# A change to a kernel

A Trainium2 kernel in raw Bass. Each change is traced through the code before it is run; then its result is given, and at the end why.

## The inputs

From the reference program:

~~~python
kernel_name = 'mk_conv_preact_d1_conv_nchw384_r2_1af4f1'
_drawn_inputs = setup_inputs
def setup_inputs(seed: int=0):
    np.random.seed(seed)
    _w = jnp.asarray
    def _rec_inputs():
        import jax
        import jax.numpy as jnp
        _gk = jax.random.key(seed)
        x = -0.0003483 + 1 * jax.random.normal(jax.random.fold_in(_gk, 1), (16, 192, 48, 48), jnp.float32)
        return x
    x = _rec_inputs()
    def _L0_conv_setup():
        import jax, jax.numpy as jnp
        import numpy as np
        EPS = 1e-12
        key = jax.random.key(seed)
        k1, k2, k3 = jax.random.split(key, 3)
        b, c, H, W = (16, 192, 48, 48)
        heads = 8
        x = jax.random.normal(k1, (b, c, H, W), dtype=jnp.float32)
        w_qkv = jax.random.normal(k2, (c, 3 * c), dtype=jnp.float32) / np.sqrt(c)
        temperature = jnp.ones((1, heads, 1, 1), dtype=jnp.float32)
        w_out = jax.random.normal(k3, (c, c), dtype=jnp.float32) / np.sqrt(c)
        b_out = jnp.zeros((c,), dtype=jnp.float32)
        return {'x': x, 'w_qkv': w_qkv, 'temperature': temperature, 'w_out': w_out, 'b_out': b_out}
    _L0_conv_all = _L0_conv_setup()
    _L0_conv_in = {k: v for k, v in _L0_conv_all.items() if k in ('w_qkv', 'temperature', 'w_out', 'b_out')}
    del _L0_conv_all
    return {'x': x, 'L0_conv_w_qkv': _L0_conv_in['w_qkv'], 'L0_conv_temperature': _L0_conv_in['temperature'], 'L0_conv_w_out': _L0_conv_in['w_out'], 'L0_conv_b_out': _L0_conv_in['b_out']}
def setup_inputs(seed=0):
    import zlib
    import numpy as np
    out = dict(_drawn_inputs(seed))
    spreads = {'L0_conv_temperature': (1.0, 0.2), 'L0_conv_b_out': (0.0, 0.1)}
    factors = {}
    for name, (base, spread) in spreads.items():
        noise = np.random.default_rng([zlib.crc32(name.encode()), seed]).standard_normal(out[name].shape)
        drawn = base * np.exp(spread * noise) if base else spread * noise
        out[name] = jnp.asarray(drawn.astype(out[name].dtype))
    for name, factor in factors.items():
        out[name] = (out[name] * factor).astype(out[name].dtype)
    return out
~~~

## The kernel

This version passes the check below. Parts that the changes do not touch are left out, as marked.

~~~python
from contextlib import ExitStack
import numpy as np
import concourse.bass as bass
from concourse import mybir
ALU = mybir.AluOpType
ACT = mybir.ActivationFunctionType
F32 = mybir.dt.float32
F16 = mybir.dt.float16
BF16 = mybir.dt.bfloat16
AX_X = mybir.AxisListType.X
P = 128
HEADS = 8
CG = 6
GN_EPS = 1e-5
NORM_EPS = 1e-12
NX = 3
TOK_RING = 3
GN_COL = 400
X_SCALE = 1 / 8
M_SCALE = 8.0
W_SCALE = 16.0
A_SCALE = 16.0
NORM_FACTOR = W_SCALE * X_SCALE ** 2
LOGIT_FACTOR = NORM_FACTOR / (W_SCALE ** 2 * X_SCALE ** 2)
M_EVAC = M_SCALE / (W_SCALE ** 2 * A_SCALE)
G_C, G_HL, G_B = 192, 256, 448
def slot_is_vector(j):
    return j % 3 == 2
def preact_attention(nc, x, w_qkv, temperature, w_out, b_out, ident, groups, headmask, out):
    B, C, H, W = x.shape
    N = H * W
    D = C // HEADS
    C1 = C - P
    PAIRS = B // 2
    SLOTS = N // P
    HC = C // 2
    NH = HEADS // 2
    HALF = N // 2
    TILE = 3 * N
    BLOCKS = [(c, min(512, N - c)) for c in range(0, N, 512)]
    NB = len(BLOCKS)
    OUTS = [(t, c, w) for t in (0, 2, 1) for c, w in BLOCKS]
    NO = len(OUTS)
    NV = sum(slot_is_vector(j) for j in range(SLOTS))
    NA = SLOTS - NV
    CHUNKS = [(t, hf) for hf in (0, 1) for t in (0, 2, 1)]
    NC_ = len(CHUNKS)
    assert C == 192 and N % P == 0 and (2 * NO) % 2 == 0 and SLOTS % 6 == 0 and PAIRS % 2 == 0
    x_d = x.rearrange("b c h w -> b c (h w)")
    o_d = out.rearrange("b c h w -> b c (h w)")
    with ExitStack() as ctx:
        def sb(name, shape, dt=F32):
            return ctx.enter_context(nc.sbuf_tensor(name, shape, dt))
        def sem(name):
            return ctx.enter_context(nc.semaphore(name))
        x_sb = sb("x_sb", [P, NX * TILE])
        h_sb = sb("h_sb", [P, 2, 3, N], F16)
        l_sb = sb("l_sb", [P, 2, 3, N], F16)
        xn = sb("xn", [P, 2, HALF])
        tok = sb("tok", [P, TOK_RING, 2, 384], F16)
        w0 = sb("w0", [P, 3 * C])
        w1 = sb("w1", [P, 3 * C])
# ... lines 63 to 79 left out
        bias = sb("bias", [P, 3])
# ... lines 81 to 96 left out
        pf = sb("pf", [P, 3, 2 * C])
        ph = sb("ph", [P, 3, 2 * C], F16)
        pl = sb("pl", [P, 3, 2 * C], F16)
# ... lines 100 to 121 left out
        g_ps = ctx.enter_context(nc.psum_tensor("g_ps", [P, 2, 512], F32))
        s_ps = ctx.enter_context(nc.psum_tensor("s_ps", [P, 2, 512], F32))
        t_ps = ctx.enter_context(nc.psum_tensor("t_ps", [P, 2, 1024], F16))
        o_ps = ctx.enter_context(nc.psum_tensor("o_ps", [P, 2, 512], F32))
# ... lines 126 to 131 left out
        stored = [sem(f"stored{t}") for t in range(3)]
# ... lines 133 to 138 left out
        h_ok = sem("h_ok")
        xn_ok = sem("xn_ok")
        l_ok = sem("l_ok")
# ... lines 142 to 155 left out
        ph_ok = sem("ph_ok")
        pl_ok = sem("pl_ok")
# ... lines 158 to 177 left out
        out_mm = sem("out_mm")
        out_ok = sem("out_ok")
        STAT, GVAR, NORM, SOFT, ATTN = 6, 4, 2, 5, 5
        def need(eng, s, value):
            if not isinstance(value, int) or value > 0:
                eng.wait_ge(s, value)
        class Chain:
            def __init__(self, eng, s, base, length):
                self.eng, self.s, self.base, self.length, self.n = eng, s, base, length, 0
            def then(self, ins):
                ins.then_inc(self.s, 1)
                self.n += 1
                assert self.n <= self.length
                if self.n < self.length:
                    self.eng.wait_ge(self.s, self.base + self.n)
        def xcol(q, t, c, n):
            return x_sb[:, bass.ds((q % NX) * TILE + t * N + c, n)]
        def for_pairs(eng, step):
            step(-1)
            with eng.Fori(0, PAIRS // 2 - 1, 1) as i:
                for off in (0, 1):
                    step(2 * i + off, off, i)
            step(PAIRS - 2)
            step(PAIRS - 1)
        block = ctx.enter_context(nc.Block())
        @block.sync
        def _(sp):
            def fixed(v):
                return v if isinstance(v, int) else sp.snap(v)
            def ends(q):
                at, image = [fixed((q % NX) * TILE + t * N) for t in range(3)], [fixed(2 * q + b) for b in (0, 1)]
                def tile(dram, t):
                    rows = [(slice(0, P), slice(0, P), t // 2)] if t != 1 else \
                        [(slice(C1 * b, C1 * b + C1), slice(P, C), b) for b in (0, 1)]
                    return [(x_sb[part, bass.ds(at[t], N)],
                             dram[bass.ds(image[b], 1), chan, :].rearrange("o c n -> (o c) n")) for part, chan, b in rows]
                return tile
            def load(tile, par, t):
                for chip, dram in tile(x_d, t):
                    sp.dma_start(chip, dram).then_inc(x_in[t][par], 16)
            def store(tile, t):
                for chip, dram in tile(o_d, t):
                    sp.dma_start(dram, chip).then_inc(stored[t], 16)
            def step(p, par, more):
                out_tile, done = ends(p), {t: fixed(p * NO + (k + 1) * NB) for k, t in enumerate((0, 2, 1))}
                in_tile, landed = ends(p + NX), {t: fixed((p + 1) * (32 if t == 1 else 16)) for t in range(3)}
                for t_out, t_in in ((0, None), (2, 0), (1, 2), (None, 1)):
                    if t_out is not None:
                        sp.wait_ge(out_ok, done[t_out])
                        store(out_tile, t_out)
                    if t_in is not None and more:
                        sp.wait_ge(stored[t_in], landed[t_in])
                        load(in_tile, 1 - par, t_in)
            for q in range(NX):
                if q == 2:
                    sp.wait_ge(bn_done, 3)
                for t in (0, 2, 1):
                    load(ends(q), q % 2, t)
            with sp.Fori(0, (PAIRS - NX) // 2, 1) as i:
                for off in (0, 1):
                    step(2 * i + off, off, True)
            for p in range((PAIRS - NX) // 2 * 2, PAIRS):
                step(p, p % 2, p + NX < PAIRS)
            for t in range(3):
                sp.wait_ge(stored[t], PAIRS * (32 if t == 1 else 16))
        @block.gpsimd
        def _(pool):
            def split(q, par, cs):
                for c in cs:
                    t, hf = CHUNKS[c]
                    pool.wait_ge(h_ok, q * NC_ + c + 1)
                    pool.wait_ge(xn_ok, q * NC_ + c + 1)
                    if c == 0:
                        need(pool, out_mm, (q - 1) * NO)
                    nc.gpsimd.tensor_tensor(l_sb[:, par, t, hf * HALF:hf * HALF + HALF], xn[:, c % 2, :],
                                            h_sb[:, par, t, hf * HALF:hf * HALF + HALF], ALU.subtract).then_inc(l_ok, 1)
            def group_power(q):
                pool.wait_ge(var_ok, q + 1)
                nc.gpsimd.tensor_tensor(grs[:, :], gvar[:, :], minus_half[:, :].to_broadcast([P, 3]), ALU.pow
                                        ).then_inc(grs_ok, 1)
            def norm_power(q):
                pool.wait_ge(n8_ok, q + 1)
                nc.gpsimd.tensor_tensor(r8[:, :], n8[:, :], minus_half[0:HC, :].to_broadcast([HC, 8]), ALU.pow
                                        ).then_inc(r8_ok, 1)
            def low_products(q):
                for k in range(3):
                    pool.wait_ge(ph_ok, 3 * q + k + 1)
                    nc.gpsimd.tensor_tensor(pl[:, k, :], pf[:, k, :], ph[:, k, :], ALU.subtract).then_inc(pl_ok, 1)
            def step(p, par=None, half=None):
                first = isinstance(p, int) and p < 0
                par = p % 2 if isinstance(p, int) else par
                if first:
                    group_power(0)
                    split(0, 0, range(NC_))
                more, norm_next = (not isinstance(p, int) or p + k < PAIRS for k in (1, 2))
                if norm_next:
                    group_power(p + 2)
                if more:
                    low_products(p + 1)
                if norm_next:
                    split(p + 2, par, range(2))
                if more:
                    norm_power(p + 1)
                if norm_next:
                    split(p + 2, par, range(2, NC_))
            pool.wait_ge(fills, 1)
            for_pairs(pool, step)
        @block.scalar
        def _(act):
            act.dma_start(st_grp, groups).then_inc(c_in, 16)
            act.dma_start(st_id, ident).then_inc(c_in, 16)
            act.dma_start(w0[:, :], w_qkv[0:P, :]).then_inc(c_in, 16)
            act.dma_start(w1[0:C1, :], w_qkv[P:C, :]).then_inc(c_in, 16)
            act.dma_start(w1[C1:P, :], w_qkv[P:C, :]).then_inc(c_in, 16)
            act.dma_start(mask[:, :], headmask).then_inc(c_in, 16)
            act.dma_start(st_wo, w_out.rearrange("(j p) c -> p j c", j=2)).then_inc(c_in, 16)
            with nc.allow_non_contiguous_dma(reason="biases and temperatures, once"):
                act.dma_start(bias[:, 0:1], b_out[0:P].rearrange("(p o) -> p o", o=1)).then_inc(c_in, 16)
                act.dma_start(bias[0:C1, 1:2], b_out[P:C].rearrange("(p o) -> p o", o=1)).then_inc(c_in, 16)
                act.dma_start(bias[C1:P, 1:2], b_out[P:C].rearrange("(p o) -> p o", o=1)).then_inc(c_in, 16)
                t_d = temperature.rearrange("a (j g) b c -> (a b c g) j", j=2)
                for g in range(NH):
                    act.dma_start(tmp2[g * D:g * D + D, :], t_d[g:g + 1, :].to_broadcast([D, 2])).then_inc(c_in, 16)
            def split(q, par, cs):
                for c in cs:
                    t, hf = CHUNKS[c]
                    if c == 0:
                        act.wait_ge(norm, (q + 1) * NORM)
                        need(act, out_mm, (q - 1) * NO)
                        if isinstance(q, int) and q == 0:
                            act.wait_ge(set_v, 2)
                    need(act, l_ok, q * NC_ + c - 1)
                    src = xcol(q, t, hf * HALF, HALF)
                    nc.scalar.activation(xn[:, c % 2, :], src, ACT.Identity,
                                         bias=rb[:, 1, t:t + 1], scale=rb[:, 0, t:t + 1]).then_inc(xn_ok, 1)
                    nc.scalar.activation(h_sb[:, par, t, hf * HALF:hf * HALF + HALF], src, ACT.Identity,
                                         bias=rb[:, 1, t:t + 1], scale=rb[:, 0, t:t + 1]).then_inc(h_ok, 1)
            def to_tok(q, j):
                act.wait_ge(tr_mm, q * SLOTS + j + 1)
                need(act, gram_mm, q * SLOTS + j + 1 - TOK_RING)
                nc.scalar.copy(tok[:, j % TOK_RING, :, :].rearrange("p b n -> p (b n)"), t_ps[:, j % 2, 0:768]
                               ).then_inc(tok_a, 1)
            def spread_norms(q):
                act.wait_ge(rq_mm, q + 1)
                nc.scalar.copy(rq[:, :, :].rearrange("p a c -> p (a c)"), s_ps[0:HC, 0, 0:4 * HC]).then_inc(rq_ok, 1)
            def exp(q):
                act.wait_ge(soft, (q + 1) * SOFT)
                nc.scalar.activation(ez[:, :, :], lz[:, :, :], ACT.Exp).then_inc(exp_ok, 1)
            def high_v(q):
                for b in (0, 1):
                    act.wait_ge(v_mm, 2 * q + b + 1)
                    nc.scalar.copy(vh[:, b, :], s_ps[0:HC, b, 0:2 * C]).then_inc(vh_ok, 1)
            def high_m(q):
                act.wait_ge(fills, 1)
                act.wait_ge(m_mm, 2 * q + 1)
                nc.scalar.mul(mh0[:, :, :].rearrange("p b c -> p (b c)"), s_ps[:, 0, 0:2 * C], M_EVAC).then_inc(mh_ok, 1)
                act.wait_ge(m_mm, 2 * q + 2)
                m1 = mh1[:, :, :].rearrange("p t c -> p (t c)")
                nc.scalar.mul(m1[0:C1, 0:C], s_ps[0:C1, 1, 0:C], M_EVAC)
                nc.scalar.mul(m1[C1:P, C:2 * C], s_ps[C1:P, 1, 0:C], M_EVAC).then_inc(mh_ok, 1)
            def small_gram(q):
                act.wait_ge(gram_mm, (q + 1) * SLOTS)
                for b in (0, 1):
                    nc.scalar.copy(e16[:, b, :], g_ps[:, b, G_C:512]).then_inc(e_ok, 1)
            def high_gram(q):
                for b in (0, 1):
                    act.wait_ge(gfull, 2 * q + b + 1)
                    nc.scalar.copy(q16[:, b, 0, :], g_ps[:, b, 0:256]).then_inc(gh_ok, 1)
            def high_t(q, k):
                src = g_ps[:, k, :] if k < 2 else s_ps[:, 0, :]
                act.wait_ge(t_mm, 3 * q + k + 1)
                nc.scalar.copy(tq[:, k, 0, :], src[:, 0:C]).then_inc(th_ok, 1)
            def high_p(q, k):
                act.wait_ge(pf_ok, 3 * q + k + 1)
                nc.scalar.copy(ph[:, k, :], pf[:, k, :]).then_inc(ph_ok, 1)
            LATE = 2
            def step(p, par=None, half=None):
                first = isinstance(p, int) and p < 0
                loop = not isinstance(p, int)
                par = p % 2 if not loop else par
                if first:
                    split(0, 0, range(NC_))
                gram, small = loop or p + 1 < PAIRS, not first
                late = {1: NC_ - 2, 4: NC_ - 1}
                for j in range(SLOTS):
                    if gram and not slot_is_vector(j):
                        to_tok(p + 1, j)
                    if gram and not first and j in late:
                        split(p + 1, 1 - par, [late[j]])
                    if small and j == 1:
                        spread_norms(p)
                    if small and j == 5:
                        exp(p)
                    if small and j == 10:
                        high_v(p)
                    if small and j == 13:
                        high_m(p)
                if gram:
                    small_gram(p + 1)
                    high_gram(p + 1)
                    high_t(p + 1, 0)
                    for k in (1, 2):
                        high_t(p + 1, k)
                        high_p(p + 1, k - 1)
                    high_p(p + 1, 2)
                if loop or p + 2 < PAIRS:
                    split(p + 2, par, range(NC_ - LATE))
            for_pairs(act, step)
        @block.vector
        def _(dve):
            V = nc.vector
# ... lines 389 to 416 left out
            dve.wait_ge(fills, 1)
            def low(dst, src, hi):
                return V.scalar_tensor_tensor(out=dst, in0=src, scalar=W_SCALE, in1=hi, op0=ALU.mult, op1=ALU.subtract)
            low(wl0[:, :], w0[:, qk], wh0[:, :])
# ... lines 421 to 427 left out
            wv_ps = s_ps[0:HC, 0, 0:2 * C].rearrange("p (j c) -> p j c", j=2)
            V.tensor_scalar(wvh[:, :, :], wv_ps, W_SCALE, None, ALU.mult).then_inc(set_v, 1)
            dve.wait_ge(set_v, 3)
            low(wvl[:, :, :], wv_ps, wvh[:, :, :]).then_inc(set_v, 1)
            def piece(q, par, half, k):
                t, (c, w) = (0, 2, 1)[k // NB], BLOCKS[k % NB]
                if k % NB == 0:
                    dve.wait_ge(x_in[t][par], (half + 1) * (32 if t == 1 else 16))
                ins = V.bn_stats(bnst[:, t, 6 * (k % NB):6 * (k % NB) + 6], xcol(q, t, c, w))
                if k % NB == NB - 1:
                    ins.then_inc(bn_done, 1)
            def channel_stats(q):
                dve.wait_ge(bn_done, 3 * q + 3)
                V.memset(msq[:, :], 0.0)
# ... lines 442 to 462 left out
            def scale_shift(q):
                dve.wait_ge(grs_ok, q + 1)
                need(dve, h_ok, q * NC_)
                ch = Chain(dve, norm, q * NORM, NORM)
                ch.then(V.tensor_scalar(rb[:, 0, :], grs[:, :], X_SCALE, None, ALU.mult))
                ch.then(V.scalar_tensor_tensor(out=rb[:, 1, :], in0=gsum[:, :, 0], scalar=-1.0, in1=rb[:, 0, :],
                                               op0=ALU.mult, op1=ALU.mult))
            def to_tok(q, j):
                dve.wait_ge(tr_mm, q * SLOTS + j + 1)
                need(dve, gram_mm, q * SLOTS + j + 1 - TOK_RING)
                V.tensor_copy(tok[:, j % TOK_RING, :, :].rearrange("p b n -> p (b n)"), t_ps[:, j % 2, 0:768]
                              ).then_inc(tok_v, 1)
            def norms(q):
                dve.wait_ge(nrm_mm, q + 1)
                V.tensor_scalar(n8[:, :], s_ps[0:HC, 0, 0:8], NORM_EPS ** 2 * NORM_FACTOR, None, ALU.max
                                ).then_inc(n8_ok, 1)
            def diagonals(q):
                dve.wait_ge(r8_ok, q + 1)
                V.tensor_tensor(dq[:, :, :], r8[:, 4:8].unsqueeze(2).to_broadcast([HC, 4, HC]),
                                id32[:, :].unsqueeze(1).to_broadcast([HC, 4, HC]), ALU.mult).then_inc(dq_ok, 1)
                V.tensor_tensor(rk[:, :], r8[:, 0:4], temp4[:, :], ALU.mult).then_inc(rk_ok, 1)
# ... lines 484 to 513 left out
            def low_v(q):
                for b in (0, 1):
                    dve.wait_ge(vh_ok, 2 * q + b + 1)
                    V.tensor_tensor(vl[:, b, :], s_ps[0:HC, b, 0:2 * C], vh[:, b, :], ALU.subtract).then_inc(vl_ok, 1)
            def low_m(q):
# ... lines 519 to 526 left out
                lowm(l1[C1:P, C:2 * C], s_ps[C1:P, 1, 0:C], h1[C1:P, C:2 * C]).then_inc(ml_ok, 1)
            def low_gram(q):
                for b in (0, 1):
                    dve.wait_ge(gh_ok, 2 * q + b + 1)
                    V.tensor_tensor(q16[:, b, 1, :], g_ps[:, b, 0:256], q16[:, b, 0, :], ALU.subtract
                                    ).then_inc(gl_ok, 1)
            def z_copy(q):
                dve.wait_ge(z_mm, q + 1)
                V.tensor_copy(z16[:, :, :].rearrange("p b c -> p (b c)"), z_ps).then_inc(z_ok, 1)
            def low_t(q, k):
                src = g_ps[:, k, :] if k < 2 else s_ps[:, 0, :]
                dve.wait_ge(th_ok, 3 * q + k + 1)
                w = (w0 if k < 2 else w1)[:, qk]
                V.tensor_tensor(pf[:, k, :], src[:, 0:2 * C], w, ALU.mult).then_inc(pf_ok, 1)
                V.tensor_tensor(tq[:, k, 1, :], src[:, 0:C], tq[:, k, 0, :], ALU.subtract).then_inc(tl_ok, 1)
            def result(q, par, n):
                t, c, w = OUTS[n]
                dve.wait_ge(out_mm, q * NO + n + 1)
                xs = xcol(q, t, c, w)
                V.scalar_tensor_tensor(out=xs, in0=o_ps[:, (par + n) % 2, 0:w], scalar=bias[:, t:t + 1], in1=xs,
                                       op0=ALU.add, op1=ALU.add).then_inc(out_ok, 1)
            def step(p, par=None, half=None):
                first = isinstance(p, int) and p < 0
                loop = not isinstance(p, int)
                if not loop:
                    par, half = p % 2, p // 2
                if first:
                    for k in range(3 * NB):
                        piece(0, 0, 0, k)
                    channel_stats(0)
                    group_variance(0)
                    scale_shift(0)
                gram, small, norm_next = loop or p + 1 < PAIRS, not first, loop or p + 2 < PAIRS
                pieces = list(range(3 * NB)) if norm_next else []
                if small:
                    diagonals(p)
                for j in range(SLOTS):
                    if gram and slot_is_vector(j):
                        to_tok(p + 1, j)
                    if small and j == 2:
                        softmax_in(p)
                    if small and j == 5:
                        softmax_out(p)
                    if small and j == 11:
                        low_v(p)
                    if small and j == 14:
                        low_m(p)
                    if j >= 6 and pieces:
                        piece(p + 2, par, half + 1, pieces.pop(0))
                for n in range(NO):
                    if small:
                        result(p, par, n)
                    if gram and n == 1:
                        low_gram(p + 1)
                    if pieces:
                        piece(p + 2, par, half + 1, pieces.pop(0))
                    if gram and n == 3:
                        z_copy(p + 1)
                    if norm_next and n == 4:
                        channel_stats(p + 2)
                    if norm_next and n == 6:
                        group_variance(p + 2)
                    if norm_next and n == 7:
                        scale_shift(p + 2)
                    if gram and n == 10:
                        norms(p + 1)
                    if gram and n in (5, 7, 8):
                        low_t(p + 1, {5: 0, 7: 1, 8: 2}[n])
            for_pairs(dve, step)
        @block.tensor
        def _(pe):
            def mm(dst, lhs, rhs, start, stop=False):
                return nc.tensor.matmul(dst, lhs, rhs, start=start, stop=stop, skip_group_check=True)
            pe.wait_ge(c_in, 16 * (10 + NH))
            for j in (0, 1):
                cols = slice(2 * C + HC * j, 2 * C + HC * j + HC)
                nc.tensor.transpose(s_ps[0:HC, 0, C * j:C * j + P], w0[:, cols], st_id)
                last = nc.tensor.transpose(s_ps[0:HC, 0, C * j + P:C * j + C], w1[0:C1, cols], st_id[0:C1, 0:C1])
            last.then_inc(wv_tr, 1)
            def group_sums(q):
                pe.wait_ge(stat, (q + 1) * STAT)
                for dst, srcs in ((0, ((0, 0), (1, 4))), (1, ((1, 1), (0, 2), (2, 3))), (2, ((2, 0), (1, 5)))):
                    for k, (src, g) in enumerate(srcs):
                        last = mm(s_ps[:, 1, GN_COL + 6 * dst:GN_COL + 6 * dst + 6], grp[:, g, :],
                                  parts[:, :, src, :], k == 0, k == len(srcs) - 1)
                last.then_inc(gn_mm, 1)
            def transposes(q, par, j):
                if j < 2:
                    need(pe, tok_v, q * NV)
                    need(pe, tok_a, q * NA)
                elif slot_is_vector(j - 2):
                    pe.wait_ge(tok_v, q * NV + (j - 2) // 3 + 1)
                else:
                    pe.wait_ge(tok_a, q * NA + (j - 2) - (j - 1) // 3 + 1)
                if j == 0:
                    pe.wait_ge(h_ok, q * NC_ + 3)
                    pe.wait_ge(l_ok, q * NC_ + 3)
                if j * P == HALF:
                    pe.wait_ge(h_ok, q * NC_ + 6)
                    pe.wait_ge(l_ok, q * NC_ + 6)
                bank = t_ps[:, j % 2, 0:768].rearrange("p (b n) -> p b n", b=2)
                px = slice(P * j, P * j + P)
                for b in (0, 1):
                    nc.tensor.transpose(bank[:, b, 0:P], h_sb[:, par, 2 * b, px], id16[:, :])
                    nc.tensor.transpose(bank[:, b, 256:384], l_sb[:, par, 2 * b, px], id16[:, :])
                nc.tensor.transpose(bank[:, :, P:P + C1], h_sb[:, par, 1, px], id16[:, :])
                nc.tensor.transpose(bank[:, :, P + C1:P + 2 * C1], l_sb[:, par, 1, px], id16[:, :]).then_inc(tr_mm, 1)
            def gram(q, j):
                if slot_is_vector(j):
                    pe.wait_ge(tok_v, q * NV + j // 3 + 1)
                else:
                    pe.wait_ge(tok_a, q * NA + j - (j + 1) // 3 + 1)
                if j == 0:
                    need(pe, tl_ok, 3 * q)
# ... lines 641 to 659 left out
            def gram_weights(q, ready):
                z = z16
                if not ready:
                    pe.wait_ge(gl_ok, 2 * q + 2)
                else:
                    pe.wait_ge(z_ok, q + 1)
                for b in (0, 1):
                    dst = g_ps[:, b, 0:2 * C]
                    hi, lo = (q16[:, b, i, 0:P] for i in (0, 1))
                    if not ready:
                        mm(dst, hi, wh0[:, :], True)
                        mm(dst, hi, wl0[:, :], False)
                        mm(dst, lo, wh0[:, :], False)
                    else:
                        mm(dst, z[:, b, 0:P], wh1[:, :], False)
                        mm(dst, z[:, b, 0:P], wl1[:, :], False, True).then_inc(t_mm, 1)
                if not ready:
                    need(pe, ml_ok, 2 * q)
                for k in (range(3, 5) if ready else range(3)):
                    for b in (0, 1):
                        dst = s_ps[C1 * b:C1 * b + C1, 0, 0:2 * C]
                        hi, lo = (q16[:, b, i, P:C] for i in (0, 1))
                        lhs, rhs = ((hi, wh0), (hi, wl0), (lo, wh0), (z[:, b, P:C], wh1), (z[:, b, P:C], wl1))[k]
                        last = mm(dst, lhs, rhs[:, :], k == 0, k == 4)
                if ready:
                    last.then_inc(t_mm, 1)
                    return
                for b in (0, 1):
                    for i in (0, 1):
                        rows = slice(C1 * i, C1 * i + C1)
                        nc.tensor.transpose(z_ps[rows, C * b:C * b + P], q16[:, b, i, P:C], id16[:, :])
                        last = nc.tensor.transpose(z_ps[rows, C * b + P:C * b + C], q16[0:C1, b, i, C:256],
                                                   id16[0:C1, 0:C1])
                last.then_inc(z_mm, 1)
# ... lines 694 to 715 left out
            def spread_norms(q):
                pe.wait_ge(dq_ok, q + 1)
                mm(s_ps[0:HC, 0, 0:4 * HC], mask[:, :], dq[:, :, :].rearrange("p a c -> p (a c)"), True, True
                   ).then_inc(rq_mm, 1)
# ... lines 720 to 729 left out
            def folded_weights(q):
                pe.wait_ge(vl_ok, 2 * q + 2)
                for b in (0, 1):
                    for j in (0, 1):
# ... lines 734 to 744 left out
                                      wo[:, j, P * b:P * b + C], j == 0 and k == 0, j == 1 and k == 2)
                last.then_inc(m_mm, 1)
            def result(q, par, n):
                t, c, w = OUTS[n]
                if n == 0:
                    pe.wait_ge(ml_ok, 2 * q + 2)
                if n >= 2:
                    pe.wait_ge(out_ok, q * NO + n - 1)
                dst = o_ps[:, (par + n) % 2, 0:w]
                h, l = (a[:, par, :, c:c + w] for a in (h_sb, l_sb))
                if t != 1:
                    b = t // 2
                    mm(dst, mh0[:, b, 0:P], h[:, t, :], True)
                    mm(dst, mh0[:, b, 0:P], l[:, t, :], False)
                    mm(dst, mh1[:, t, :], h[:, 1, :], False)
                    mm(dst, mh1[:, t, :], l[:, 1, :], False)
                    mm(dst, ml0[:, b, 0:P], h[:, t, :], False)
                    mm(dst, ml1[:, t, :], h[:, 1, :], False, True).then_inc(out_mm, 1)
                else:
                    mm(dst, mh1[:, 1, :], h[:, 1, :], True)
                    mm(dst, mh1[:, 1, :], l[:, 1, :], False)
                    mm(dst, ml1[:, 1, :], h[:, 1, :], False)
                    for k, (m, a) in enumerate(((mh0, h), (mh0, l), (ml0, h))):
                        for b in (0, 1):
                            last = mm(dst[C1 * b:C1 * b + C1, :], m[:, b, P:C], a[:, 2 * b, :], False, k == 2)
                    last.then_inc(out_mm, 1)
            def step(p, par=None, half=None):
                first = isinstance(p, int) and p < 0
                loop = not isinstance(p, int)
                par = p % 2 if not loop else par
                if first:
                    pe.wait_ge(set_v, 4)
                    pe.wait_ge(fills, 1)
                    group_sums(0)
                more, small, norm_next = loop or p + 1 < PAIRS, not first, loop or p + 2 < PAIRS
                if more:
                    transposes(p + 1, 1 - par, 0)
                    transposes(p + 1, 1 - par, 1)
                for j in range(SLOTS):
                    if more:
                        gram(p + 1, j)
                        if j + 2 < SLOTS:
                            transposes(p + 1, 1 - par, j + 2)
                    if small and j == 0:
                        spread_norms(p)
                    if small and j == 8:
                        attn_values(p)
                    if small and j == 11:
                        folded_weights(p)
                for n in range(NO):
                    if small:
                        result(p, par, n)
                    if more and n == 0:
                        finish_gram(p + 1)
                    if more and n == 2:
                        gram_weights(p + 1, False)
                    if more and n == 4:
                        gram_weights(p + 1, True)
                    if norm_next and n == 5:
                        group_sums(p + 2)
                    if more and n == 9:
                        norms_and_scores(p + 1)
            for_pairs(pe, step)
def constants():
    C, C1 = 192, 64
    channel = [np.arange(P), P + np.arange(P) % C1, np.arange(P)]
    image = [np.zeros(P, int), np.arange(P) // C1, np.ones(P, int)]
    grp = np.zeros((P, 6, P), np.float32)
    for n, (src, dst) in enumerate(((0, 0), (1, 1), (0, 1), (2, 1), (1, 0), (1, 2))):
# ... lines 814 to 818 left out
_INS = ['x', 'L0_conv_w_qkv', 'L0_conv_temperature', 'L0_conv_w_out', 'L0_conv_b_out']
_OUTS = [((16, 192, 48, 48), 'float32')]
def kernel(**inputs):
# ... lines 822 to 829 left out
    for name, a in given.items():
        arrays[f"in_{name}_dram"] = a
        args.append(nc.dram_tensor(f"in_{name}_dram", a.shape, _mybir.dt.from_np(a.dtype), kind="ExternalInput").ap())
    for i, (shape, dtype) in enumerate(_OUTS):
        dt = _mybir.dt.from_np(_np.dtype(dtype))
        args.append(nc.dram_tensor(f"out_{i}_dram", shape, dt, kind="ExternalOutput").ap())
# ... lines 836 to 840 left out
~~~

## The check

Each version is built for the chip and then run in the instruction-level simulator with its race detector on. The run must end, and the outputs must be finite and agree with the reference within bounds. A version can fail by a data race, a semaphore race, a deadlock, NaN or inf, wrong values, a read of memory that it has not written, or a refusal by the build. The simulator fills memory that was never written with NaN and refuses most reads of bytes that still belong to an earlier tile.

## Change 1, to the kernel above

~~~diff
--- before.py
+++ after.py
@@ -15,6 +15,7 @@
 NORM_EPS = 1e-12
 NX = 3
 TOK_RING = 3
+XN_RING = 3
 GN_COL = 400
 X_SCALE = 1 / 8
 M_SCALE = 8.0
@@ -24,6 +25,14 @@
 LOGIT_FACTOR = NORM_FACTOR / (W_SCALE ** 2 * X_SCALE ** 2)
 M_EVAC = M_SCALE / (W_SCALE ** 2 * A_SCALE)
 G_C, G_HL, G_B = 192, 256, 448
+PE_A = {2: ["spread"], 8: ["v"], 12: ["m"]}
+PE_B = {1: ["gram"], 3: ["w0"], 5: ["w1"], 6: ["sums"], 12: ["norms"]}
+ACT_A = {0: [6], 2: ["spread"], 3: [7], 5: ["exp"], 6: [8], 9: ["v"], 13: ["m"]}
+ACT_B = ["t0", "t1", "p0", "t2", "p1", "p2", 0, 1, 2, 3, 4, 5]
+POOL_B = ["power", "p0", "p1", "p2", 0, 1, 2, "norms", 3, 4, 5, 6, 7, 8]
+VEC_A = {0: ["diag"], 3: ["soft_in"], 6: ["soft_out"], 9: ["v"], 13: ["m"]}
+VEC_B = {1: ["gram"], 4: ["z"], 5: ["t0"], 6: ["t1", "stats"], 7: ["t2"], 8: ["var"], 9: ["scale"], 13: ["norms"]}
+BN_A, BN_B = {n: 1 for n in range(8, 18)}, {n: 1 for n in range(0, 5)}
 def slot_is_vector(j):
     return j % 3 == 2
 def preact_attention(nc, x, w_qkv, temperature, w_out, b_out, ident, groups, headmask, out):
@@ -35,17 +44,19 @@
     SLOTS = N // P
     HC = C // 2
     NH = HEADS // 2
-    HALF = N // 2
+    GROUPS = 3
+    GW = N // GROUPS
+    BW = GW // 2
     TILE = 3 * N
-    BLOCKS = [(c, min(512, N - c)) for c in range(0, N, 512)]
-    NB = len(BLOCKS)
-    OUTS = [(t, c, w) for t in (0, 2, 1) for c, w in BLOCKS]
+    BN = [(c, min(512, N - c)) for c in range(0, N, 512)]
+    NB = len(BN)
+    OUTS = [(t, g * GW + k * BW) for g in range(GROUPS) for t in (0, 2, 1) for k in (0, 1)]
     NO = len(OUTS)
     NV = sum(slot_is_vector(j) for j in range(SLOTS))
     NA = SLOTS - NV
-    CHUNKS = [(t, hf) for hf in (0, 1) for t in (0, 2, 1)]
+    CHUNKS = [(t, g) for g in range(GROUPS) for t in (0, 2, 1)]
     NC_ = len(CHUNKS)
-    assert C == 192 and N % P == 0 and (2 * NO) % 2 == 0 and SLOTS % 6 == 0 and PAIRS % 2 == 0
+    assert C == 192 and GW % P == 0 and SLOTS % 6 == 0 and PAIRS % 2 == 0
     x_d = x.rearrange("b c h w -> b c (h w)")
     o_d = out.rearrange("b c h w -> b c (h w)")
     with ExitStack() as ctx:
@@ -56,7 +67,7 @@
         x_sb = sb("x_sb", [P, NX * TILE])
         h_sb = sb("h_sb", [P, 2, 3, N], F16)
         l_sb = sb("l_sb", [P, 2, 3, N], F16)
-        xn = sb("xn", [P, 2, HALF])
+        xn = sb("xn", [P, XN_RING, GW])
         tok = sb("tok", [P, TOK_RING, 2, 384], F16)
         w0 = sb("w0", [P, 3 * C])
         w1 = sb("w1", [P, 3 * C])
@@ -204,53 +215,52 @@
         def _(sp):
             def fixed(v):
                 return v if isinstance(v, int) else sp.snap(v)
-            def ends(q):
-                at, image = [fixed((q % NX) * TILE + t * N) for t in range(3)], [fixed(2 * q + b) for b in (0, 1)]
-                def tile(dram, t):
-                    rows = [(slice(0, P), slice(0, P), t // 2)] if t != 1 else \
-                        [(slice(C1 * b, C1 * b + C1), slice(P, C), b) for b in (0, 1)]
-                    return [(x_sb[part, bass.ds(at[t], N)],
-                             dram[bass.ds(image[b], 1), chan, :].rearrange("o c n -> (o c) n")) for part, chan, b in rows]
-                return tile
-            def load(tile, par, t):
-                for chip, dram in tile(x_d, t):
+            def places(q):
+                return [[fixed((q % NX) * TILE + t * N + g * GW) for t in range(3)] for g in range(GROUPS)]
+            def images(q):
+                return [fixed(2 * q + b) for b in (0, 1)]
+            def ends(at, image, dram, t, c, n):
+                rows = [(slice(0, P), slice(0, P), t // 2)] if t != 1 else \
+                    [(slice(C1 * b, C1 * b + C1), slice(P, C), b) for b in (0, 1)]
+                return [(x_sb[part, bass.ds(at[t], n)],
+                         dram[bass.ds(image[b], 1), chan, c:c + n].rearrange("o c n -> (o c) n")) for part, chan, b in rows]
+            def load(at, image, par, t):
+                for chip, dram in ends(at[0], image, x_d, t, 0, N):
                     sp.dma_start(chip, dram).then_inc(x_in[t][par], 16)
-            def store(tile, t):
-                for chip, dram in tile(o_d, t):
-                    sp.dma_start(dram, chip).then_inc(stored[t], 16)
             def step(p, par, more):
-                out_tile, done = ends(p), {t: fixed(p * NO + (k + 1) * NB) for k, t in enumerate((0, 2, 1))}
-                in_tile, landed = ends(p + NX), {t: fixed((p + 1) * (32 if t == 1 else 16)) for t in range(3)}
-                for t_out, t_in in ((0, None), (2, 0), (1, 2), (None, 1)):
-                    if t_out is not None:
-                        sp.wait_ge(out_ok, done[t_out])
-                        store(out_tile, t_out)
-                    if t_in is not None and more:
-                        sp.wait_ge(stored[t_in], landed[t_in])
-                        load(in_tile, 1 - par, t_in)
+                at, image, done = places(p), images(p), [fixed(p * NO + 2 * k + 2) for k in range(3 * GROUPS)]
+                image_in = images(p + NX)
+                landed = {t: fixed((p + 1) * GROUPS * (32 if t == 1 else 16)) for t in range(3)}
+                for k, (t, g) in enumerate(CHUNKS):
+                    sp.wait_ge(out_ok, done[k])
+                    for chip, dram in ends(at[g], image, o_d, t, g * GW, GW):
+                        sp.dma_start(dram, chip).then_inc(stored[t], 16)
+                if more:
+                    for t in (0, 2, 1):
+                        sp.wait_ge(stored[t], landed[t])
+                        load(at, image_in, 1 - par, t)
             for q in range(NX):
                 if q == 2:
                     sp.wait_ge(bn_done, 3)
                 for t in (0, 2, 1):
-                    load(ends(q), q % 2, t)
+                    load(places(q), images(q), q % 2, t)
             with sp.Fori(0, (PAIRS - NX) // 2, 1) as i:
                 for off in (0, 1):
                     step(2 * i + off, off, True)
             for p in range((PAIRS - NX) // 2 * 2, PAIRS):
                 step(p, p % 2, p + NX < PAIRS)
             for t in range(3):
-                sp.wait_ge(stored[t], PAIRS * (32 if t == 1 else 16))
+                sp.wait_ge(stored[t], PAIRS * GROUPS * (32 if t == 1 else 16))
         @block.gpsimd
         def _(pool):
             def split(q, par, cs):
                 for c in cs:
-                    t, hf = CHUNKS[c]
+                    t, g = CHUNKS[c]
+                    cols = slice(g * GW, g * GW + GW)
                     pool.wait_ge(h_ok, q * NC_ + c + 1)
                     pool.wait_ge(xn_ok, q * NC_ + c + 1)
-                    if c == 0:
-                        need(pool, out_mm, (q - 1) * NO)
-                    nc.gpsimd.tensor_tensor(l_sb[:, par, t, hf * HALF:hf * HALF + HALF], xn[:, c % 2, :],
-                                            h_sb[:, par, t, hf * HALF:hf * HALF + HALF], ALU.subtract).then_inc(l_ok, 1)
+                    nc.gpsimd.tensor_tensor(l_sb[:, par, t, cols], xn[:, c % XN_RING, :], h_sb[:, par, t, cols],
+                                            ALU.subtract).then_inc(l_ok, 1)
             def group_power(q):
                 pool.wait_ge(var_ok, q + 1)
                 nc.gpsimd.tensor_tensor(grs[:, :], gvar[:, :], minus_half[:, :].to_broadcast([P, 3]), ALU.pow
@@ -259,10 +269,9 @@
                 pool.wait_ge(n8_ok, q + 1)
                 nc.gpsimd.tensor_tensor(r8[:, :], n8[:, :], minus_half[0:HC, :].to_broadcast([HC, 8]), ALU.pow
                                         ).then_inc(r8_ok, 1)
-            def low_products(q):
-                for k in range(3):
-                    pool.wait_ge(ph_ok, 3 * q + k + 1)
-                    nc.gpsimd.tensor_tensor(pl[:, k, :], pf[:, k, :], ph[:, k, :], ALU.subtract).then_inc(pl_ok, 1)
+            def low_product(q, k):
+                pool.wait_ge(ph_ok, 3 * q + k + 1)
+                nc.gpsimd.tensor_tensor(pl[:, k, :], pf[:, k, :], ph[:, k, :], ALU.subtract).then_inc(pl_ok, 1)
             def step(p, par=None, half=None):
                 first = isinstance(p, int) and p < 0
                 par = p % 2 if isinstance(p, int) else par
@@ -270,16 +279,15 @@
                     group_power(0)
                     split(0, 0, range(NC_))
                 more, norm_next = (not isinstance(p, int) or p + k < PAIRS for k in (1, 2))
-                if norm_next:
-                    group_power(p + 2)
-                if more:
-                    low_products(p + 1)
-                if norm_next:
-                    split(p + 2, par, range(2))
-                if more:
-                    norm_power(p + 1)
-                if norm_next:
-                    split(p + 2, par, range(2, NC_))
+                for what in POOL_B:
+                    if isinstance(what, int):
+                        if norm_next:
+                            split(p + 2, par, [what])
+                    elif what == "power":
+                        if norm_next:
+                            group_power(p + 2)
+                    elif more:
+                        norm_power(p + 1) if what == "norms" else low_product(p + 1, int(what[1]))
             pool.wait_ge(fills, 1)
             for_pairs(pool, step)
         @block.scalar
@@ -300,17 +308,18 @@
                     act.dma_start(tmp2[g * D:g * D + D, :], t_d[g:g + 1, :].to_broadcast([D, 2])).then_inc(c_in, 16)
             def split(q, par, cs):
                 for c in cs:
-                    t, hf = CHUNKS[c]
+                    t, g = CHUNKS[c]
                     if c == 0:
                         act.wait_ge(norm, (q + 1) * NORM)
-                        need(act, out_mm, (q - 1) * NO)
                         if isinstance(q, int) and q == 0:
                             act.wait_ge(set_v, 2)
-                    need(act, l_ok, q * NC_ + c - 1)
-                    src = xcol(q, t, hf * HALF, HALF)
-                    nc.scalar.activation(xn[:, c % 2, :], src, ACT.Identity,
+                    need(act, l_ok, q * NC_ + c + 1 - XN_RING)
+                    if t == 0:
+                        need(act, out_mm, (q - 2) * NO + (g + 1) * NO // GROUPS)
+                    src = xcol(q, t, g * GW, GW)
+                    nc.scalar.activation(xn[:, c % XN_RING, :], src, ACT.Identity,
                                          bias=rb[:, 1, t:t + 1], scale=rb[:, 0, t:t + 1]).then_inc(xn_ok, 1)
-                    nc.scalar.activation(h_sb[:, par, t, hf * HALF:hf * HALF + HALF], src, ACT.Identity,
+                    nc.scalar.activation(h_sb[:, par, t, g * GW:g * GW + GW], src, ACT.Identity,
                                          bias=rb[:, 1, t:t + 1], scale=rb[:, 0, t:t + 1]).then_inc(h_ok, 1)
             def to_tok(q, j):
                 act.wait_ge(tr_mm, q * SLOTS + j + 1)
@@ -350,38 +359,31 @@
             def high_p(q, k):
                 act.wait_ge(pf_ok, 3 * q + k + 1)
                 nc.scalar.copy(ph[:, k, :], pf[:, k, :]).then_inc(ph_ok, 1)
-            LATE = 2
             def step(p, par=None, half=None):
                 first = isinstance(p, int) and p < 0
                 loop = not isinstance(p, int)
                 par = p % 2 if not loop else par
                 if first:
                     split(0, 0, range(NC_))
-                gram, small = loop or p + 1 < PAIRS, not first
-                late = {1: NC_ - 2, 4: NC_ - 1}
+                gram, small, norm_next = loop or p + 1 < PAIRS, not first, loop or p + 2 < PAIRS
                 for j in range(SLOTS):
                     if gram and not slot_is_vector(j):
                         to_tok(p + 1, j)
-                    if gram and not first and j in late:
-                        split(p + 1, 1 - par, [late[j]])
-                    if small and j == 1:
-                        spread_norms(p)
-                    if small and j == 5:
-                        exp(p)
-                    if small and j == 10:
-                        high_v(p)
-                    if small and j == 13:
-                        high_m(p)
+                    for what in ACT_A.get(j, ()):
+                        if isinstance(what, int):
+                            if gram and not first:
+                                split(p + 1, 1 - par, [what])
+                        elif small:
+                            {"spread": spread_norms, "exp": exp, "v": high_v, "m": high_m}[what](p)
                 if gram:
                     small_gram(p + 1)
                     high_gram(p + 1)
-                    high_t(p + 1, 0)
-                    for k in (1, 2):
-                        high_t(p + 1, k)
-                        high_p(p + 1, k - 1)
-                    high_p(p + 1, 2)
-                if loop or p + 2 < PAIRS:
-                    split(p + 2, par, range(NC_ - LATE))
+                for what in ACT_B:
+                    if isinstance(what, int):
+                        if norm_next:
+                            split(p + 2, par, [what])
+                    elif gram:
+                        {"t": high_t, "p": high_p}[what[0]](p + 1, int(what[1]))
             for_pairs(act, step)
         @block.vector
         def _(dve):
@@ -430,7 +432,7 @@
             dve.wait_ge(set_v, 3)
             low(wvl[:, :, :], wv_ps, wvh[:, :, :]).then_inc(set_v, 1)
             def piece(q, par, half, k):
-                t, (c, w) = (0, 2, 1)[k // NB], BLOCKS[k % NB]
+                t, (c, w) = (0, 2, 1)[k // NB], BN[k % NB]
                 if k % NB == 0:
                     dve.wait_ge(x_in[t][par], (half + 1) * (32 if t == 1 else 16))
                 ins = V.bn_stats(bnst[:, t, 6 * (k % NB):6 * (k % NB) + 6], xcol(q, t, c, w))
@@ -539,11 +541,11 @@
                 w = (w0 if k < 2 else w1)[:, qk]
                 V.tensor_tensor(pf[:, k, :], src[:, 0:2 * C], w, ALU.mult).then_inc(pf_ok, 1)
                 V.tensor_tensor(tq[:, k, 1, :], src[:, 0:C], tq[:, k, 0, :], ALU.subtract).then_inc(tl_ok, 1)
-            def result(q, par, n):
-                t, c, w = OUTS[n]
+            def result(q, n):
+                (t, c), w = OUTS[n], BW
                 dve.wait_ge(out_mm, q * NO + n + 1)
                 xs = xcol(q, t, c, w)
-                V.scalar_tensor_tensor(out=xs, in0=o_ps[:, (par + n) % 2, 0:w], scalar=bias[:, t:t + 1], in1=xs,
+                V.scalar_tensor_tensor(out=xs, in0=o_ps[:, n % 2, 0:w], scalar=bias[:, t:t + 1], in1=xs,
                                        op0=ALU.add, op1=ALU.add).then_inc(out_ok, 1)
             def step(p, par=None, half=None):
                 first = isinstance(p, int) and p < 0
@@ -558,40 +560,29 @@
                     scale_shift(0)
                 gram, small, norm_next = loop or p + 1 < PAIRS, not first, loop or p + 2 < PAIRS
                 pieces = list(range(3 * NB)) if norm_next else []
-                if small:
-                    diagonals(p)
+                def partial(count):
+                    for _ in range(count if pieces else 0):
+                        piece(p + 2, par, half + 1, pieces.pop(0))
                 for j in range(SLOTS):
                     if gram and slot_is_vector(j):
                         to_tok(p + 1, j)
-                    if small and j == 2:
-                        softmax_in(p)
-                    if small and j == 5:
-                        softmax_out(p)
-                    if small and j == 11:
-                        low_v(p)
-                    if small and j == 14:
-                        low_m(p)
-                    if j >= 6 and pieces:
-                        piece(p + 2, par, half + 1, pieces.pop(0))
+                    for what in VEC_A.get(j, ()) if small else ():
+                        {"diag": diagonals, "soft_in": softmax_in, "soft_out": softmax_out, "v": low_v, "m": low_m}[what](p)
+                    partial(BN_A.get(j, 0))
                 for n in range(NO):
                     if small:
-                        result(p, par, n)
-                    if gram and n == 1:
-                        low_gram(p + 1)
-                    if pieces:
-                        piece(p + 2, par, half + 1, pieces.pop(0))
-                    if gram and n == 3:
-                        z_copy(p + 1)
-                    if norm_next and n == 4:
-                        channel_stats(p + 2)
-                    if norm_next and n == 6:
-                        group_variance(p + 2)
-                    if norm_next and n == 7:
-                        scale_shift(p + 2)
-                    if gram and n == 10:
-                        norms(p + 1)
-                    if gram and n in (5, 7, 8):
-                        low_t(p + 1, {5: 0, 7: 1, 8: 2}[n])
+                        result(p, n)
+                    for what in VEC_B.get(n, ()):
+                        if what in ("stats", "var", "scale"):
+                            if norm_next:
+                                {"stats": channel_stats, "var": group_variance, "scale": scale_shift}[what](p + 2)
+                        elif gram:
+                            if what[0] == "t":
+                                low_t(p + 1, int(what[1]))
+                            else:
+                                {"gram": low_gram, "z": z_copy, "norms": norms}[what](p + 1)
+                    partial(BN_B.get(n, 0))
+                assert not pieces
             for_pairs(dve, step)
         @block.tensor
         def _(pe):
@@ -618,12 +609,9 @@
                     pe.wait_ge(tok_v, q * NV + (j - 2) // 3 + 1)
                 else:
                     pe.wait_ge(tok_a, q * NA + (j - 2) - (j - 1) // 3 + 1)
-                if j == 0:
-                    pe.wait_ge(h_ok, q * NC_ + 3)
-                    pe.wait_ge(l_ok, q * NC_ + 3)
-                if j * P == HALF:
-                    pe.wait_ge(h_ok, q * NC_ + 6)
-                    pe.wait_ge(l_ok, q * NC_ + 6)
+                if j * P % GW == 0:
+                    pe.wait_ge(h_ok, q * NC_ + 3 * (j * P // GW) + 3)
+                    pe.wait_ge(l_ok, q * NC_ + 3 * (j * P // GW) + 3)
                 bank = t_ps[:, j % 2, 0:768].rearrange("p (b n) -> p b n", b=2)
                 px = slice(P * j, P * j + P)
                 for b in (0, 1):
@@ -745,12 +733,12 @@
                                       wo[:, j, P * b:P * b + C], j == 0 and k == 0, j == 1 and k == 2)
                 last.then_inc(m_mm, 1)
             def result(q, par, n):
-                t, c, w = OUTS[n]
+                (t, c), w = OUTS[n], BW
                 if n == 0:
                     pe.wait_ge(ml_ok, 2 * q + 2)
                 if n >= 2:
                     pe.wait_ge(out_ok, q * NO + n - 1)
-                dst = o_ps[:, (par + n) % 2, 0:w]
+                dst = o_ps[:, n % 2, 0:w]
                 h, l = (a[:, par, :, c:c + w] for a in (h_sb, l_sb))
                 if t != 1:
                     b = t // 2
@@ -785,25 +773,20 @@
                         gram(p + 1, j)
                         if j + 2 < SLOTS:
                             transposes(p + 1, 1 - par, j + 2)
-                    if small and j == 0:
-                        spread_norms(p)
-                    if small and j == 8:
-                        attn_values(p)
-                    if small and j == 11:
-                        folded_weights(p)
+                    for what in PE_A.get(j, ()) if small else ():
+                        {"spread": spread_norms, "v": attn_values, "m": folded_weights}[what](p)
                 for n in range(NO):
                     if small:
                         result(p, par, n)
-                    if more and n == 0:
-                        finish_gram(p + 1)
-                    if more and n == 2:
-                        gram_weights(p + 1, False)
-                    if more and n == 4:
-                        gram_weights(p + 1, True)
-                    if norm_next and n == 5:
-                        group_sums(p + 2)
-                    if more and n == 9:
-                        norms_and_scores(p + 1)
+                    for what in PE_B.get(n, ()):
+                        if what == "sums":
+                            if norm_next:
+                                group_sums(p + 2)
+                        elif more:
+                            if what[0] == "w":
+                                gram_weights(p + 1, what == "w1")
+                            else:
+                                {"gram": finish_gram, "norms": norms_and_scores}[what](p + 1)
             for_pairs(pe, step)
 def constants():
     C, C1 = 192, 64
~~~

### Trace

1. Hunks in order.
 - Constants: `XN_RING = 3` and the tables `PE_A/PE_B/ACT_A/ACT_B/POOL_B/VEC_A/VEC_B/BN_A/BN_B`.
 - Shapes: `GROUPS`=3, `GW`=768, `BW`=384, `BN` replaces `BLOCKS`; `NO` 15→18, `NC_` 6→9; `OUTS` is ordered by group.
 - `xn` becomes `[P, 3, 768]`.
 - SP: stores per (t, group), loads after all stores of a pair; `stored` counts triple.
 - Pool: 9 chunks, `out_mm` wait removed, order from `POOL_B`.
 - ACT: new waits on `l_ok` and `out_mm`; chunks 6–8 are late.
 - DVE: `result` uses bank `n % 2`; order from `VEC_A/VEC_B`.
 - PE: `h_ok/l_ok` waits at j=0, 6, 12; bank `n % 2`; order from `PE_A/PE_B`.

2. Space and counts. `xn` was 2·1152·4 = 9216 bytes and is 3·768·4 = 9216 bytes. `NB` stays 5, so there are 15 pieces: `BN_A` gives 10 (j=8..17) and `BN_B` 5 (n=0..4). `assert not pieces` holds, also at p=-1, where `norm_next` is true. `stats` at n=6 follows the last piece at n=4.

3. `xn` ring. Chunk c of pair q has global index G = 9q+c, and since 9 is a multiple of 3, slot `c % 3` is G mod 3. Its previous user is G-3, whose subtract raises `l_ok` to G-2. The wait is `q * NC_ + c + 1 - XN_RING` = G-2, exactly that. For q=0, c=0..2 the value is not positive, and no earlier chunk is there to protect.

4. Do h and l get overwritten too early? Pair q overwrites the parity of q-2. ACT waits `(q - 2) * NO + (g + 1) * NO // GROUPS` at t=0, the first chunk of each group in `CHUNKS`. For q=2 this is 6, 12, 18. Outputs 0..5 read columns 0..767 only (c=0 or 384, width 384), so 6 covers group 0 for all three t; the later groups follow likewise. Transposes of q-2 are earlier on PE, and the Trainium skill's TensorE page says matmuls complete in program order. The chunks t=2 and t=1 come behind on ACT, which the same page calls strict FIFO.

5. Pool lost `need(pool, out_mm, ...)`. Its `l_sb` write still waits `h_ok` for that very chunk, incremented by an ACT instruction placed after the `out_mm` wait. PE's reads are therefore ordered before it through ACT.

6. Symbolic waits. Late chunk 6 in the loop has q = 2i+off+1, giving (2i+off-1)·18+18. At i=0, off=0 the intermediate is -18 and the total 0, a wait already met. The printed code does not show how the builder lowers that expression; the arithmetic sum itself is nonnegative.

7. Banks of `o_ps`. `NO`=18 is even, so dropping `par` keeps alternation across pairs. For n≥2, `out_ok` ≥ 18q+n-1 means output n-2 is evacuated. For n=0 and 1, `ml_ok` ≥ 2q+2 comes from DVE's `low_m(q)`, issued after every result of q-1. PE and DVE use the same bank index, and 384 fp32 is 1536 bytes, within one bank.

8. Stores. `done[k]` = 18p+2k+2, and chunk k is outputs 2k and 2k+1 with the same (t, g), so 768 columns are finished. Each pair adds 3·16 to `stored[0]` and `stored[2]`, 3·32 to `stored[1]`; `landed` agrees. Could a partial sum from several DMAs satisfy the wait? It demands the full total of everything issued so far, with no later store of that t issued. p=13..15 issue no load, and the final 16·48 and 16·96 match.

9. Loads. `at[0]` is the base of buffer p%3, equal to (p+3)%3, and full N is loaded; parity `1 - par` matches p+3. Earlier ACT and DVE reads of that x precede its results through `h_ok`, PE and `out_mm`, and the stores are awaited. DVE has met the older `x_in` wait of that parity by then: pair 4 loads in step 1, while pair 2's wait lies in DVE step 0. The body snaps about 25 values per step against about 16 before; the printed code shows no register limit.

10. PE waits. j=6 needs 9q+6 and j=12 needs 9q+9. Transpose 12 of p+1 is issued at PE j=10; ACT does chunks 6, 7, 8 at j=0, 3, 6 and needs only `l_ok` of chunks 3..5, plus `out_mm` 18p, from the previous step. Pool reaches chunk 3 after `norm_power(p)`, fed by DVE n=13 of step p-1. No cycle there.

11. First phase by hand.
 - PE spread is at j=2 after gram 2, whose token comes from DVE j=2, ahead of `soft_in` at j=3; ACT spread is at j=2.
 - `exp` at ACT j=5 follows `soft_in`; `soft_out` is at DVE j=6.
 - PE `v` is at j=8 after token 8 from DVE j=8; ACT and DVE `v` at j=9.
 - PE `m` is at j=12, ACT and DVE `m` at j=13; ACT token 13 needs transpose 13, issued at PE j=11.
 Each consumer sits behind its producers. Waits inside `softmax_in`, `softmax_out`, `attn_values`, `low_m` are left out.

12. Second phase.
 - `finish_gram` n=1, `low_gram` n=1, `w0` n=3, `z_copy` n=4, `w1` n=5, `t0` n=5, `t1` and stats n=6, sums n=6, `t2` n=7, var n=8, scale n=9.
 - PE's sums wait on `stat`, which DVE issues after result 6 and `t1`; both need only PE work through n=6, and `t_mm` is from n=5.
 - Pool's `power` needs DVE n=8, and its products then need `ph_ok`; PE norms at n=12 and DVE norms at n=13 come later.
 - ACT reaches chunk 0 after `p2`; chunk 5 needs only Pool chunk 2, which precedes Pool's `norms`.
 - `scale_shift(p+2)` needs `h_ok` 9(p+2), met by ACT's late chunks.

13. PSUM overlap. Could norms at PE n=12 collide with DVE reading group sums? Result 12 waits for DVE result 10, issued after `group_variance` (n=8) and `t2` (n=7), so those reads are over. `w0` waits `ml_ok` before writing `s_ps`, and `w1` waits `z_ok` before sums follow. The interiors of `finish_gram` and `norms_and_scores` are left out.

14. Weighing. No printed line yields a race, a cycle or a wrong index. The riskiest new access is the early overwrite of `h_sb/l_sb` per group, closed by `need(act, out_mm, (q - 2) * NO + (g + 1) * NO // GROUPS)`, with `h_ok` carrying it to Pool. Residual risk lies in SP's larger number of snapped values and in the omitted functions. The forecast is a pass.

Verdict before the run: it passes the check (chance of passing: 84 in 100).

### Result

The version passed the check.

## Why change 1 passed

A near version failed with a semaphore race:

~~~text
SemaphoreRace: The program ends on core 0 but no engine of the core is ordered after these semaphore increments. Wait for each on core 0 before the program ends (a plain Pool drain also waits for Pool's own DMAs):
  semaphore $110 stored0: SP (I-509) (incremented it to 256), SP (I-516) (incremented it to 272), SP (I-523) (incremented it to 288), 5 more, and last SP (I-565) (incremented it to 384)
  semaphore $111 stored1: SP (I-513) (incremented it to 496), SP (I-514) (incremented it to 512), SP (I-520) (incremented it to 528), 14 more, and last SP (I-570) (incremented it to 768)
[cut]
~~~

From that version to this one:

~~~diff
--- before.py
+++ after.py
@@ -251,5 +251,5 @@
                 step(p, p % 2, p + NX < PAIRS)
             for t in range(3):
-                sp.wait_ge(stored[t], PAIRS * (32 if t == 1 else 16))
+                sp.wait_ge(stored[t], PAIRS * GROUPS * (32 if t == 1 else 16))
         @block.gpsimd
         def _(pool):
~~~

The easiest place to break was the end of the SP queue. Each pair now stores every tile in `GROUPS` = 3 pieces, so `stored[0]` and `stored[2]` gain 48 a pair and `stored[1]` gains 96. With `PAIRS` = 16 // 2 = 8 the totals are 384 and 768, the last values in the message. `sp.wait_ge(stored[t], PAIRS * GROUPS * (32 if t == 1 else 16))` asks for exactly that.

The near version differs only in that line and asked for 128 and 256. The waits before loads had already gone further: the last reloading pair is p = 4, with `landed` 5·48 = 240 and 5·96 = 480. The message's unordered increments begin one step above, at 256 and 496, and run to the end: 9 for `stored0`, 18 for `stored1`. These are the stores of pairs 5, 6 and 7, which have no reload behind them. The message supplies the rule for such DMA increments: some engine must be ordered after each of them before the program ends. What it says of `stored2`, if anything, is cut.

The per-group reuse of `h_sb` holds by `need(act, out_mm, (q - 2) * NO + (g + 1) * NO // GROUPS)`: six outputs per group, and outputs 0 to 5 read columns 0 to 767 only.

On a chip. No chip run of this version is shown, and a pass in the simulator leaves that open.

The trace in hindsight. The forecast was right. Step 8 decided it: it compared increments per pair with both `landed` and the final wait, the very line the near version got wrong. Its formula was right but its pair count was not. "p=13..15 issue no load" should be p = 5, 6, 7, since `PAIRS` is 8; "the final 16·48 and 16·96 match" should be 8·48 = 384 and 8·96 = 768. The pass settles, for build and simulator, the doubts about the lowered `out_mm` expression (step 6) and the 25 snapped values (step 9). Steps 11 to 13 leaned on left-out functions such as `softmax_in`, `finish_gram` and `norms_and_scores`.

To carry over. When a change splits each store into several DMAs, recount every wait on the store semaphore, above all the final one, because the last pairs have no reload wait to cover them.
